# A change to a kernel

A Trainium2 kernel in raw Bass. Each change is traced through the code before it is run; then its result is given, and at the end why.

## The inputs

The reference program's inputs, by name, type and shape:

~~~text
x: float32 [32, 128, 512]
ctx_512: float32 [32, 128, 128]
g_xattn: float32 [1]
g_ffn: float32 [1]
L0_ffn_Wg1: float32 [8, 512]
L0_ffn_Wg2: float32 [8, 8]
L0_ffn_Wup: float32 [8, 256, 512]
L0_ffn_bup: float32 [8, 256]
L0_ffn_Wdown: float32 [8, 512, 256]
L0_ffn_bdown: float32 [8, 512]
~~~

## The kernel

This version passes the check below. Parts that the changes do not touch are left out, as marked.

~~~python
import concourse.bass as bass
from concourse import mybir
from contextlib import ExitStack
F32 = mybir.dt.float32
F32R = mybir.dt.float32r
BF16 = mybir.dt.bfloat16
I32 = mybir.dt.int32
U32 = mybir.dt.uint32
ALU = mybir.AluOpType
ACT = mybir.ActivationFunctionType
X_AXIS = mybir.AxisListType.X
P = 128
B, S, D = 32, 128, 512
KV, G, HD = 8, 4, 16
H = KV * G
E, HE = 8, 256
DC, HC = D // P, HE // P
# ... lines 18 to 35 stand in the diff
def wait(eng, sem, value):
    if not isinstance(value, int) or value > 0:
        eng.wait_ge(sem, value)
def pipeline(eng, step, steps, first, last, unroll):
    for s in range(first):
        step(s, s % unroll)
    with eng.Fori(0, (last - first) // unroll) as i:
        for u in range(unroll):
            step(i * unroll + (first + u), (first + u) % unroll)
# ... lines 45 to 52 stand in the diff
        for u in range(unroll):
# ... lines 54 to 62 stand in the diff
        def sb(name, shape, dt, stack=top):
            return stack.enter_context(nc.sbuf_tensor(name, shape, dt))
        def sem(name):
# ... lines 66 to 90 stand in the diff
        probs = sb("probs", [P, KV * G * S], F32, p1)
        o_sb = sb("o_sb", [P, G * S], F32, p1)
        x_res = [sb(f"x_res{i}", [P, D], F32, p1) for i in range(2)]
        z_t = sb("z_t", [P, D], F32, p1)
# ... lines 95 to 101 left out
        before = sb("before", [P, P], BF16, p1)
# ... lines 103 to 124 left out
        pos = sb("pos", [P, E], F32, p1)
        junk = sb("junk", [P, 3 * E], F32, p1)
# ... lines 127 to 173 stand in the diff
        bank_q, bank_a, bank_b, bank_c = (top.enter_context(nc.psum_tensor(f"bank_{n}", [P, 512], F32)) for n in "qabc")
        bank = [s_ps[:, 0:512], s_ps[:, 512:1024], st_ps[:, 0:512], st_ps[:, 512:1024],
                bank_q[:, :], bank_a[:, :], bank_b[:, :], bank_c[:, :]]
        const_ready = sem("const_ready")
        const_dma = sem("const_dma")
        gate_ready = sem("gate_ready")
# ... lines 180 to 186 left out
        qt_done, kt_done, qt_copied, kt_copied = sem("qt_done"), sem("kt_done"), sem("qt_copied"), sem("kt_copied")
# ... lines 188 to 197 left out
        top_done, idx_done, idxf_done, masks_done, m12_done, gap_done = (
            sem(n) for n in ("top_done", "idx_done", "idxf_done", "masks_done", "m12_done", "gap_done"))
        rank_done, pos_done, run_done, slot_done, sloti_done, slotall_done = (
            sem(n) for n in ("rank_done", "pos_done", "run_done", "slot_done", "sloti_done", "slotall_done"))
# ... lines 202 to 221 stand in the diff
        def ring2(b, p, per=16):
# ... lines 223 to 234 stand in the diff
                b, p = s - O_LOAD, (u - O_LOAD) % 2
                if valid(b):
                    wait(sp, n_done, b - 1)
                    sp.dma_start(x_in[p][:, :], x_d[bass.ds(b, 1), :, :].rearrange("a s d -> (a s) d")).then_inc(x_loaded[p], 16)
# ... lines 239 to 242 left out
                if valid(b):
                    wait(sp, z_done, b - 1)
                    wait(sp, res_stored[p], ring2(b - 2, p))
                    sp.dma_start(x_res[p][:, :], x_d[bass.ds(b, 1), :, :].rearrange("a s d -> (a s) d")).then_inc(res_loaded[p], 16)
                b = s - O_LOAD
                if valid(b):
# ... lines 249 to 306 stand in the diff
            def hold(i, n):
                wait(pool, held[i], n)
                g.tensor_tensor(tock[:, i:i + 1], tick[:, :], tick[:, :], ALU.mult).then_inc(held[i], 1)
            g.memset(ident_f[:, :], 0.0).then_inc(const_ready, 1)
# ... lines 311 to 315 left out
            g.memset(tick[:, :], 1.0).then_inc(const_ready, 1)
            g.memset(z_t[:, :], 0.0).then_inc(const_ready, 1)
            for i in range(RING):
# ... lines 319 to 333 stand in the diff
            g.affine_select(out=before[:, :], in_=before[:, :], compare_op=ALU.is_ge, fill=1.0, base=0,
                            pattern=[[-1, P]], channel_multiplier=1).then_inc(const_ready, 1)
            g.affine_select(out=tooth[:, :], in_=tooth[:, :], compare_op=ALU.is_ge, fill=0.0, base=-HD,
# ... lines 337 to 340 left out
            last = g.memset(v_aug[0][:, :].rearrange("p (k c) -> p k c", c=32)[:, :, HD:HD + 1], 1.0)
            for i in range(1, RING):
                last = g.memset(v_aug[i][:, :].rearrange("p (k c) -> p k c", c=32)[:, :, HD:HD + 1], 1.0)
            last.then_inc(const_ready, 1)
            def step(s, u):
# ... lines 346 to 362 left out
                if valid(b7):
                    pool.wait_ge(sloti_done, b7 + 1)
# ... lines 365 to 371 stand in the diff
                    wait(pool, n_done, b0)
# ... lines 373 to 400 stand in the diff
            act.dma_start(gates_raw[:, 0:1], gx_d.rearrange("(a n) -> a n", a=1).to_broadcast([P, 1])).then_inc(const_dma, 16)
            act.dma_start(gates_raw[:, 1:2], gf_d.rearrange("(a n) -> a n", a=1).to_broadcast([P, 1])).then_inc(const_dma, 16)
# ... lines 403 to 409 stand in the diff
                b1, p1_, r1 = s - O_NORM, (u - O_NORM) % 2, (u - O_NORM) % RING
                b3, p3_ = s - O_ST, (u - O_ST) % 2
# ... lines 412 to 446 left out
                if valid(b1):
                    act.wait_ge(kt_done, b1 + 1)
                    wait(act, st_done[1], 2 * (b1 - 4) + 2)
                    for i in range(2):
                        a.activation(k_t[r1][:, i * P:(i + 1) * P], bank_c[:, 0:P], ACT.Copy,
                                     scale=parity[:, i:i + 1]).then_inc(kt_copied, 1)
# ... lines 453 to 455 left out
                    o_out(b4, 1)
                if valid(b3):
# ... lines 458 to 471 stand in the diff
            a.activation(egap[:, :], gap_all[:, :], ACT.Exp).then_inc(exp2_done, 1)
            def tile_step(s, u, fresh):
# ... lines 474 to 479 left out
                if valid(t, TILES):
                    act.wait_ge(ft_done, t + 1)
                    wait(act, up_done, t - 1)
                    a.activation(zh[p][:, :], bank[p][:, :], ACT.Copy).then_inc(zh_done, 1)
# ... lines 484 to 497 stand in the diff
            v.tensor_scalar(parity[:, 0:1], parity[:, 1:2], -1.0, 1.0, ALU.mult, ALU.add).then_inc(parity_done, 1)
            dve.wait_ge(parity_done, 4)
# ... lines 500 to 505 left out
            def attend(b, q, grp):
                o = bank_b[:, :].rearrange("p (g k c) -> p g k c", g=G, c=32)
                dve.wait_ge(rden_done, 2 * b + grp + 1)
                if grp == 0:
                    wait(dve, scattered[q], ring4(b - RING, q, 32))
                v.tensor_tensor(
                    z[q][:, :].rearrange("p (k g d) -> p g k d", g=G, d=HD)[:, :, 4 * grp:4 * grp + 4, :],
# ... lines 513 to 518 stand in the diff
                b2, p2_ = s - O_S, (u - O_S) % 2
                b3, p3_ = s - O_ST, (u - O_ST) % 2
                b4, q4 = s - O_OUT, (u - O_OUT) % RING
                b5, p5_, q5 = s - O_GATE, (u - O_GATE) % 2, (u - O_GATE) % RING
                b6, p6_ = s - O_ROUTE, (u - O_ROUTE) % 2
                b7, p7_, q7 = s - O_SLOT, (u - O_SLOT) % 2, (u - O_SLOT) % RING
# ... lines 525 to 547 left out
                    attend(b5, q5, 1)
                if valid(b2):
# ... lines 550 to 557 stand in the diff
                    dve.wait_ge(res_done, b5 + 1)
                    v.bn_stats(st_o[:, :], x_res[p5_][:, :]).then_inc(o_stats, 1)
                if valid(b5):
                    dve.wait_ge(o_stats, b5 + 1)
# ... lines 562 to 569 stand in the diff
                    dve.wait_ge(lg2_done, b6 + 1)
# ... lines 571 to 614 left out
                if valid(b6):
                    dve.wait_ge(idxf_done, b6 + 1)
                    v.tensor_scalar(m1[p6_][:, :], e_diff[:, 0:E], idxf[:, 0:1], None,
# ... lines 618 to 677 stand in the diff
                if valid(t, TILES):
                    dve.wait_ge(hh_done, t + 1)
                    wait(dve, dn_done, t - 1)
# ... lines 681 to 689 left out
                if valid(t, TILES):
# ... lines 691 to 694 left out
                    wait(dve, tanh_done, t - 1)
                    v.tensor_tensor(u_sb[p][:, :], bank[2 + p][:, 0:HE], bup[:, bass.ds(e * HE, HE)],
# ... lines 697 to 703 stand in the diff
                    e = expert_of(dve, t) if fresh else expert[1]
                    if isinstance(t, int) and t == 0:
                        dve.wait_ge(bdn_loaded, 16)
                    dve.wait_ge(dn_done, t + 1)
# ... lines 708 to 730 stand in the diff
                b1, p1_ = s - O_NORM, (u - O_NORM) % 2
                b2, r2 = s - O_S, (u - O_S) % RING
                b3, p3_, r3 = s - O_ST, (u - O_ST) % 2, (u - O_ST) % RING
# ... lines 734 to 736 left out
                b7, p7_ = s - O_SLOT, (u - O_SLOT) % 2
# ... lines 738 to 828 left out
                if valid(b1):
# ... lines 830 to 835 left out
                    pe.wait_ge(n_done, b1 + 1)
                    if valid(b3):
                        pe.wait_ge(nmt_copied, b3 + 1)
# ... lines 839 to 845 stand in the diff
                    pe.wait_ge(z_done, b5 + 1)
                    if valid(b1):
                        pe.wait_ge(kt_copied, 2 * b1 + 2)
                    elif valid(b6):
                        pe.wait_ge(lg_copied, b6 + 1)
                    for c in range(DC):
                        last = t_.transpose(bank_c[:, P * c:P * c + P], z[q5][:, P * c:P * c + P], ident_f[:, :])
                    last.then_inc(zt_done, 1)
# ... lines 854 to 866 stand in the diff
                if valid(t, TILES):
                    pe.wait_ge(tile_loaded[r], ring4(t, r, 16))
                    for c in range(DC):
                        last = t_.transpose(bank[p][:, P * c:P * c + P], z_s[r][:, P * c:P * c + P], ident_f[:, :])
                    last.then_inc(ft_done, 1)
                t, p = s - 3, (u - 3) % 2
# ... lines 873 to 879 stand in the diff
                    pe.wait_ge(zl_done, t + 1)
                    o = bank[2 + p][:, 0:HE]
                    for c in range(DC):
                        cols = bass.ds(expert[0] * (DC * HE) + c * HE, HE)
                        t_.matmul(o, zh[p][:, P * c:P * c + P], w_hi[:, cols], start=(c == 0), stop=False)
                        t_.matmul(o, zh[p][:, P * c:P * c + P], w_lo[:, cols], start=False, stop=False)
                        last = t_.matmul(o, zl[p][:, P * c:P * c + P], w_hi[:, cols], start=False, stop=(c == DC - 1))
# ... lines 887 to 929 left out
~~~

## The check

Each version is built for the chip and then run in the instruction-level simulator with its race detector on. The run must end, and the outputs must be finite and agree with the reference within bounds. A version can fail by a data race, a semaphore race, a deadlock, NaN or inf, wrong values, a read of memory that it has not written, or a refusal by the build. The simulator fills memory that was never written with NaN and refuses most reads of bytes that still belong to an earlier tile.

## Change 1, to the kernel above

~~~diff
--- before.py
+++ after.py
@@ -18,18 +18,25 @@
 PAIRS = KV // 2
 ROWS32 = 2 * HD
 HALF = G * P
-REGION = P + B * S
-TILES = 2 * B * S // P + E - 1
-ROWS = E * REGION
+NA = 21
+NB = B - NA
+SPLIT = ((0, NA), (NA, NB))
+REGION = tuple(P + n * S for _, n in SPLIT)
+NTILES = tuple(2 * n + E - 1 for _, n in SPLIT)
+TILE0 = (0, NTILES[0])
+TILES = sum(NTILES)
+ROWS = tuple(E * n for n in REGION)
 WCHUNK = 512
 WCOLS = E * (DC * HE + HC * D)
 DOWN0 = E * DC * HE
 EPS = 1e-5
+TAB0 = 30
 O_LOAD, O_NORM, O_S, O_ST, O_OUT, O_GATE, O_ROUTE, O_SLOT = range(8)
 STEPS = B + O_SLOT
 LOOP0 = 12
-MIXLAG = 4
-MIXRING = 8
+YRING = 3
+RRING = 4
+MIX0 = NTILES[0] + 7
 RING = 4
 def valid(b, n=B):
     return not isinstance(b, int) or 0 <= b < n
@@ -45,8 +52,7 @@
     for s in range(last, steps):
         step(s, s % unroll)
 def tile_pipeline(eng, step):
-    first, unroll = 8, 16
-    last = first + (TILES - first) // unroll * unroll
+    first, last, unroll = 16, 48, 16
     for s in range(first):
         step(s, s % unroll, s == 0)
     with eng.Fori(0, (last - first) // unroll) as i:
@@ -54,9 +60,15 @@
             step(i * unroll + (first + u), u, u == 0)
     for s in range(last, TILES + 4):
         step(s, s % unroll, s == last)
+def split_at(b):
+    return isinstance(b, int) and b >= NA
+def part_of(t):
+    return 1 if isinstance(t, int) and t >= NTILES[0] else 0
+def mixed_at(s):
+    return [m for m in range(NA) if isinstance(s, int) and MIX0 + m * (TILES + 3 - MIX0) // (NA - 1) == s]
 def block_kernel(nc, x_d, ctx_d, gx_d, gf_d, wg1_d, wg2_d, w_d, bup_d, bdn_d, out_d):
-    slots_d = nc.dram_tensor("slots", (ROWS, D), F32, kind="Internal").ap()
-    y_d = nc.dram_tensor("expert_out", (TILES * P, D), F32, kind="Internal").ap()
+    slots_d = [nc.dram_tensor(f"slots{i}", (ROWS[i], D), F32, kind="Internal").ap() for i in range(2)]
+    y_d = [nc.dram_tensor(f"expert_out{i}", (NTILES[i] * P, D), F32, kind="Internal").ap() for i in range(2)]
     x2_d = nc.dram_tensor("x2_scratch", (B, S, D), F32, kind="Internal").ap()
     top = ExitStack()
     with top:
@@ -66,25 +78,42 @@
             return top.enter_context(nc.semaphore(name))
         slot_all = sb("slot_all", [P, 2 * B], F32)
         gap_all = sb("gap_all", [P, B], F32)
-        run = sb("run", [P, E], F32)
-        ebase = sb("ebase", [P, E], F32)
+        run = [sb(f"run{i}", [P, E], F32) for i in range(2)]
+        ebase = [sb(f"ebase{i}", [P, E], F32) for i in range(2)]
         tick = sb("tick", [P, 1], F32)
         tock = sb("tock", [P, 3], F32)
         ident_f = sb("ident_f", [P, P], F32)
-        iota_t = sb("iota_t", [P, TILES], F32)
+        iota_t = sb("iota_t", [P, NTILES[0]], F32)
         e_diff = sb("e_diff", [P, E * E], F32)
         gates = sb("gates", [P, 2], F32)
         gates_raw = sb("gates_raw", [P, 2], F32)
         p12 = ExitStack()
         w_hi = sb("w_hi", [P, WCOLS], F32R, p12)
         w_lo = sb("w_lo", [P, WCOLS], F32R, p12)
+        z_s = [sb(f"z_s{i}", [P, D], F32, p12) for i in range(RING)]
+        count = sb("count", [P, E], F32, p12)
+        ntile = sb("ntile", [P, E], F32, p12)
+        tend = sb("tend", [P, E], F32, p12)
+        row0 = sb("row0", [P, E], F32, p12)
+        past = sb("past", [P, NTILES[0] * E], F32, p12)
+        pastw = sb("pastw", [P, NTILES[0] * E], F32, p12)
+        tile_e = sb("tile_e", [P, NTILES[0]], F32, p12)
+        tile_r = sb("tile_r", [P, NTILES[0]], F32, p12)
+        tab_e = sb("tab_e", [P, TILES], I32, p12)
+        tab_r = sb("tab_r", [P, TILES], I32, p12)
+        upto = sb("upto", [P, E * E], F32, p12)
+        upton = sb("upton", [P, E * E], F32, p12)
+        live = sb("live", [P, NTILES[0]], F32, p12)
+        drop = sb("drop", [P, E + 1], F32, p12)
+        shift = sb("shift", [P, 2 * NA], F32, p12)
+        rows_f = sb("rows_f", [P, 2 * NA], F32, p12)
         p1 = ExitStack()
         z = [sb(f"z{i}", [P, D], F32, p1) for i in range(RING)]
         slot_i = [sb(f"slot_i{i}", [P, 2], I32, p1) for i in range(RING)]
         wst = sb("wst", [P, WCHUNK], F32, p1)
         x_in = [sb(f"x_in{i}", [P, D], F32, p1) for i in range(2)]
         c_in = [sb(f"c_in{i}", [P, P], F32, p1) for i in range(2)]
-        q_perm = [sb(f"q_perm{i}", [P, D], F32, p1) for i in range(2)]
+        q_perm = sb("q_perm", [P, D], F32, p1)
         v_aug = [sb(f"v_aug{i}", [P, KV * 32], F32, p1) for i in range(RING)]
         q_t = [sb(f"q_t{i}", [P, D], F32, p1) for i in range(RING)]
         k_t = [sb(f"k_t{i}", [P, 2 * P], F32, p1) for i in range(RING)]
@@ -127,47 +156,29 @@
         slot_f = sb("slot_f", [P, 2], F32, p1)
         p1.close()
         p23 = ExitStack()
-        r_in = [sb(f"r_in{i}", [P, D], F32, p23) for i in range(MIXRING)]
+        r_in = [sb(f"r_in{i}", [P, D], F32, p23) for i in range(RRING)]
+        y1 = [sb(f"y1_{i}", [P, D], F32, p23) for i in range(YRING)]
+        y2 = [sb(f"y2_{i}", [P, D], F32, p23) for i in range(YRING)]
         coef = [sb(f"coef{i}", [P, B], F32, p23) for i in range(2)]
         rows_all = sb("rows_all", [P, 2 * B], I32, p23)
         p2 = ExitStack()
         bup = sb("bup", [P, E * HE], F32, p2)
         bdn = sb("bdn", [P, E * D], F32, p2)
-        z_s = [sb(f"z_s{i}", [P, D], F32, p2) for i in range(RING)]
         zh = [sb(f"zh{i}", [P, D], F32R, p2) for i in range(2)]
         zl = [sb(f"zl{i}", [P, D], F32R, p2) for i in range(2)]
         u_sb = [sb(f"u_sb{i}", [P, HE], F32, p2) for i in range(2)]
         t_sb = [sb(f"t_sb{i}", [P, HE], F32, p2) for i in range(2)]
-        h_sb = [sb(f"h_sb{i}", [P, HE], F32, p2) for i in range(2)]
         hh = [sb(f"hh{i}", [P, HE], F32R, p2) for i in range(2)]
         hl = [sb(f"hl{i}", [P, HE], F32R, p2) for i in range(2)]
         y_sb = [sb(f"y_sb{i}", [P, D], F32, p2) for i in range(2)]
-        count = sb("count", [P, E], F32, p2)
-        ntile = sb("ntile", [P, E], F32, p2)
-        tend = sb("tend", [P, E], F32, p2)
-        row0 = sb("row0", [P, E], F32, p2)
-        past = sb("past", [P, TILES * E], F32, p2)
-        pastw = sb("pastw", [P, TILES * E], F32, p2)
-        tile_e = sb("tile_e", [P, TILES], F32, p2)
-        tile_r = sb("tile_r", [P, TILES], F32, p2)
-        tab_e = sb("tab_e", [P, TILES], I32, p2)
-        tab_r = sb("tab_r", [P, TILES], I32, p2)
-        upto = sb("upto", [P, E * E], F32, p2)
-        upton = sb("upton", [P, E * E], F32, p2)
-        live = sb("live", [P, TILES], F32, p2)
-        row_f = sb("row_f", [P, TILES], F32, p2)
-        drop = sb("drop", [P, E + 1], F32, p2)
-        shift = sb("shift", [P, 2 * B], F32, p2)
         egap = sb("egap", [P, B], F32, p2)
-        sden = sb("sden", [P, B], F32, p2)
         p2.close()
         p23.close()
         p12.close()
         p3 = ExitStack()
-        r_late = sb("r_late", [P, (B - MIXRING) * D], F32, p3)
-        g_idx = [sb(f"g_idx{i}", [P, 2], I32, p3) for i in range(MIXRING)]
-        y1 = [sb(f"y1_{i}", [P, D], F32, p3) for i in range(MIXRING)]
-        y2 = [sb(f"y2_{i}", [P, D], F32, p3) for i in range(MIXRING)]
+        r_late = [sb(f"r_late{i}", [P, D], F32, p3) for i in range(NB)]
+        y1_late = [sb(f"y1_late{i}", [P, D], F32, p3) for i in range(NB)]
+        y2_late = [sb(f"y2_late{i}", [P, D], F32, p3) for i in range(NB)]
         p3.close()
         s_ps = top.enter_context(nc.psum_tensor("s_ps", [P, 2 * HALF], F32))
         st_ps = top.enter_context(nc.psum_tensor("st_ps", [P, 2 * HALF], F32))
@@ -202,20 +213,24 @@
         scattered = [sem(f"scattered{i}") for i in range(RING)]
         phase1_over, phase2_over = sem("phase1_over"), sem("phase2_over")
         bup_loaded, bdn_loaded, scatter_over = sem("bup_loaded"), sem("bdn_loaded"), sem("scatter_over")
-        tab_step, tab_done, pads_done, exp2_done, coef_step = (
-            sem(n) for n in ("tab_step", "tab_done", "pads_done", "exp2_done", "coef_step"))
+        tab_step, pads_done, exp2_done, coef_step, rows_done = (
+            sem(n) for n in ("tab_step", "pads_done", "exp2_done", "coef_step", "rows_done"))
+        tab_done = [sem(f"tab_done{i}") for i in range(2)]
         tile_loaded = [sem(f"tile_loaded{i}") for i in range(RING)]
         ft_done, zh_done, zl_done, up_done, u_done, tanh_done, h_done = (
             sem(n) for n in ("ft_done", "zh_done", "zl_done", "up_done", "u_done", "tanh_done", "h_done"))
         ht_done, hh_done, hl_done, dn_done, y_done = (sem(n) for n in ("ht_done", "hh_done", "hl_done", "dn_done", "y_done"))
         y_stored = [sem(f"y_stored{i}") for i in range(2)]
-        held = [sem(f"held{i}") for i in range(3)]
-        gi_done = sem("gi_done")
-        y1_loaded = [sem(f"y1_loaded{i}") for i in range(MIXRING)]
-        y2_loaded = [sem(f"y2_loaded{i}") for i in range(MIXRING)]
-        r_loaded = [sem(f"r_loaded{i}") for i in range(MIXRING)]
-        mix1, mix2 = sem("mix1"), sem("mix2")
-        stored = [sem(f"stored{i}") for i in range(MIXRING)]
+        held = [sem(f"held{i}") for i in range(1)]
+        y1_loaded = [sem(f"y1_loaded{i}") for i in range(YRING)]
+        y2_loaded = [sem(f"y2_loaded{i}") for i in range(YRING)]
+        r_loaded = [sem(f"r_loaded{i}") for i in range(RRING)]
+        mix1, scaled, mix2 = sem("mix1"), sem("scaled"), sem("mix2")
+        stored = [sem(f"stored{i}") for i in range(RRING)]
+        y1_late_in = [sem(f"y1_late_in{i}") for i in range(NB)]
+        y2_late_in = [sem(f"y2_late_in{i}") for i in range(NB)]
+        r_late_in = [sem(f"r_late_in{i}") for i in range(NB)]
+        late1, late2, late_out = sem("late1"), sem("late2"), sem("late_out")
         def expert_of(eng, t):
             return eng.value_load(tab_e[0:1, bass.ds(t, 1)], min_val=0, max_val=E - 1)
         block = top.enter_context(nc.Block())
@@ -223,12 +238,6 @@
             return (b - p) * (per // 2) + per
         def ring4(b, q, per):
             return (b - q) * (per // 4) + per
-        def mixed(b, q):
-            return (b - q) * (16 // MIXRING) + 16
-        def residual(b):
-            if isinstance(b, int) and b < MIXRING:
-                return r_in[b][:, :]
-            return r_late[:, bass.ds(b * D - MIXRING * D, D)]
         @block.sync
         def _(sp):
             def step(s, u):
@@ -249,58 +258,80 @@
                     wait(sp, w_lo_done, b)
                     sp.dma_start(wst[:, :], w_d[bass.ds(b, 1), :, :].rearrange("a p n -> (a p) n")).then_inc(w_loaded, 16)
                 if isinstance(s, int) and s == 2:
-                    sp.wait_ge(const_ready, 22)
-                    sp.dma_start(slots_d.rearrange("(e r) d -> r e d", e=E)[0:P, :, :],
-                                 z_t[:, :].unsqueeze(1).to_broadcast([P, E, D])).then_inc(pads_done, 16)
+                    sp.wait_ge(const_ready, 24)
+                    for i in range(2):
+                        sp.dma_start(slots_d[i].rearrange("(e r) d -> r e d", e=E)[0:P, :, :],
+                                     z_t[:, :].unsqueeze(1).to_broadcast([P, E, D])).then_inc(pads_done, 16)
                 b, p = s - O_GATE, (u - O_GATE) % 2
                 if valid(b):
                     sp.wait_ge(res_done, b + 1)
                     sp.dma_start(x2_d[bass.ds(b, 1), :, :].rearrange("a s d -> (a s) d"), x_res[p][:, :]).then_inc(res_stored[p], 16)
-            pipeline(sp, step, STEPS, LOOP0, B, RING)
+            pipeline(sp, step, STEPS, LOOP0, NA + O_SLOT, RING)
+            sp.wait_ge(pads_done, 32)
+            for b in range(NA - RING, NA):
+                sp.wait_ge(scattered[b % RING], ring4(b, b % RING, 32))
+            sp.wait_ge(tab_done[0], 1)
+            def load_tile(t, r):
+                part = part_of(t)
+                row = sp.value_load(tab_r[0:1, bass.ds(t, 1)], min_val=0, max_val=ROWS[part] - P)
+                wait(sp, ft_done, t - RING + 1)
+                sp.dma_start(z_s[r][:, :], slots_d[part][bass.ds(row, P), :]).then_inc(tile_loaded[r], 16)
+            for t in range(RING):
+                load_tile(t, t)
             for p in range(2):
                 sp.wait_ge(res_stored[p], ring2(B - 2 + p, p))
             sp.drain().then_inc(phase1_over, 1)
             sp.wait_ge(phase1_over, 4)
-            sp.wait_ge(scatter_over, 1)
-            sp.wait_ge(pads_done, 16)
-            sp.wait_ge(tab_done, 1)
+            sp.dma_start(bup[:, :], bup_d.to_broadcast([P, E * HE])).then_inc(bup_loaded, 16)
+            sp.dma_start(bdn[:, :], bdn_d.to_broadcast([P, E * D])).then_inc(bdn_loaded, 16)
+            def load_residual(m):
+                wait(sp, stored[m % RRING], 16 * (m // RRING))
+                sp.dma_start(r_in[m % RRING][:, :], x2_d[m:m + 1, :, :].rearrange("a s d -> (a s) d")
+                             ).then_inc(r_loaded[m % RRING], 16)
             def tile_step(s, u, fresh):
                 t, r = s, u % RING
-                if valid(t, TILES):
-                    row = sp.value_load(tab_r[0:1, bass.ds(t, 1)], min_val=0, max_val=ROWS - P)
-                    wait(sp, ft_done, t - RING + 1)
-                    sp.dma_start(z_s[r][:, :], slots_d[bass.ds(row, P), :]).then_inc(tile_loaded[r], 16)
-                    if isinstance(t, int) and t == 1:
-                        sp.dma_start(bup[:, :], bup_d.to_broadcast([P, E * HE])).then_inc(bup_loaded, 16)
-                    if isinstance(t, int) and t == 3:
-                        sp.dma_start(bdn[:, :], bdn_d.to_broadcast([P, E * D])).then_inc(bdn_loaded, 16)
-                q = s - (TILES + 4 - MIXRING)
-                if isinstance(s, int) and q >= 0:
-                    load_residual(q, q)
+                if valid(t, TILES) and not (isinstance(t, int) and t < RING):
+                    if isinstance(t, int) and t == NTILES[0]:
+                        sp.wait_ge(tab_done[1], 1)
+                    load_tile(t, r)
                 t, p = s - 4, u % 2
                 if valid(t, TILES):
+                    part = part_of(t)
                     sp.wait_ge(y_done, t + 1)
-                    sp.dma_start(y_d[bass.ds(t * P, P), :], y_sb[p][:, :]).then_inc(y_stored[p], 16)
-            def load_residual(b, q):
-                sp.dma_start(residual(b), x2_d[bass.ds(b, 1), :, :].rearrange("a s d -> (a s) d")).then_inc(r_loaded[q], 16)
+                    sp.dma_start(y_d[part][bass.ds((t - TILE0[part]) * P, P), :], y_sb[p][:, :]).then_inc(y_stored[p], 16)
+                if isinstance(s, int) and s >= 48 and s < 48 + RRING:
+                    if s == 48:
+                        sp.wait_ge(scatter_over, 1)
+                    load_residual(s - 48)
+                for m in mixed_at(s - 2 if isinstance(s, int) else s):
+                    store_mixed(m)
+                for m in mixed_at(s - 3 if isinstance(s, int) else s):
+                    if m + RRING < NA:
+                        load_residual(m + RRING)
+            def store_mixed(m):
+                sp.wait_ge(mix2, m + 1)
+                sp.dma_start(out_d[m:m + 1, :, :].rearrange("a s d -> (a s) d"), r_in[m % RRING][:, :]
+                             ).then_inc(stored[m % RRING], 16)
             tile_pipeline(sp, tile_step)
             for p in range(2):
                 last = TILES - 1 - (TILES - 1 - p) % 2
                 sp.wait_ge(y_stored[p], ring2(last, p))
             sp.drain().then_inc(phase2_over, 1)
             sp.wait_ge(phase2_over, 5)
-            def mix_step(s, q):
-                b = s + MIXRING
-                if valid(b):
-                    sp.wait_ge(r_loaded[q], mixed(s, q))
-                    load_residual(b, q)
-                b, q = s - MIXLAG, (q - MIXLAG) % MIXRING
-                if valid(b):
-                    sp.wait_ge(mix2, b + 1)
-                    sp.dma_start(out_d[bass.ds(b, 1), :, :].rearrange("a s d -> (a s) d"), residual(b)).then_inc(stored[q], 16)
-            pipeline(sp, mix_step, B + MIXLAG, 2 * MIXRING, B - MIXRING, MIXRING)
-            for q in range(MIXRING):
-                sp.wait_ge(stored[q], mixed(B - MIXRING + q, q))
+            for i in range(NB):
+                sp.dma_start(r_late[i][:, :], x2_d[NA + i:NA + i + 1, :, :].rearrange("a s d -> (a s) d")
+                             ).then_inc(r_late_in[i], 16)
+            for s in (TILES + 4, TILES + 5):
+                for m in mixed_at(s - 2):
+                    store_mixed(m)
+            for i in range(NB):
+                sp.wait_ge(late2, i + 1)
+                sp.dma_start(out_d[NA + i:NA + i + 1, :, :].rearrange("a s d -> (a s) d"), r_late[i][:, :]
+                             ).then_inc(late_out, 16)
+            for q in range(RRING):
+                last = NA - 1 - (NA - 1 - q) % RRING
+                sp.wait_ge(stored[q], 16 * (last // RRING + 1))
+            sp.wait_ge(late_out, 16 * NB)
         @block.gpsimd
         def _(pool):
             g = nc.gpsimd
@@ -319,15 +350,16 @@
                 g.memset(v_aug[i][:, :], 0.0).then_inc(const_ready, 1)
             g.memset(nm_parts[:, :], 0.0).then_inc(const_ready, 1)
             g.memset(tooth[:, :], 1.0).then_inc(const_ready, 1)
-            g.iota(ebase[:, :], [[REGION, E]], base=P, channel_multiplier=0,
-                   allow_small_or_imprecise_dtypes=True).then_inc(const_ready, 1)
-            g.iota(run[:, :], [[REGION, E]], base=P, channel_multiplier=0,
-                   allow_small_or_imprecise_dtypes=True).then_inc(const_ready, 1)
-            g.iota(iota_t[:, :], [[1, TILES]], base=0, channel_multiplier=0,
+            for i in range(2):
+                g.iota(ebase[i][:, :], [[REGION[i], E]], base=P, channel_multiplier=0,
+                       allow_small_or_imprecise_dtypes=True).then_inc(const_ready, 1)
+                g.iota(run[i][:, :], [[REGION[i], E]], base=P, channel_multiplier=0,
+                       allow_small_or_imprecise_dtypes=True).then_inc(const_ready, 1)
+            g.iota(iota_t[:, :], [[1, NTILES[0]]], base=0, channel_multiplier=0,
                    allow_small_or_imprecise_dtypes=True).then_inc(const_ready, 1)
             g.iota(e_diff[:, :], [[-1, E], [1, E]], base=0, channel_multiplier=0,
                    allow_small_or_imprecise_dtypes=True).then_inc(const_ready, 1)
-            pool.wait_ge(const_ready, 18)
+            pool.wait_ge(const_ready, 20)
             for m in (ident_f, ident_b):
                 g.affine_select(out=m[:, :], in_=m[:, :], compare_op=ALU.not_equal, fill=1.0, base=0,
                                 pattern=[[-1, P]], channel_multiplier=1).then_inc(const_ready, 1)
@@ -365,7 +397,7 @@
                     hold(0, b7)
                     for j in range(2):
                         g.indirect_dma_start(
-                            out=slots_d, out_offset=bass.IndirectOffsetOnAxis(ap=slot_i[q7][:, j:j + 1], axis=0),
+                            out=slots_d[int(split_at(b7))], out_offset=bass.IndirectOffsetOnAxis(ap=slot_i[q7][:, j:j + 1], axis=0),
                             in_=z[q7][:, :], in_offset=None).then_inc(scattered[q7], 16)
                 if valid(b0):
                     pool.wait_ge(n_mv, b0 + 1)
@@ -373,28 +405,39 @@
                     g.tensor_tensor(ve_n[:, :], mv_n[:, 1:2], eps[:, :], ALU.add).then_inc(n_ve, 1)
                     pool.wait_ge(n_ve, b0 + 1)
                     g.tensor_tensor(rs_n[:, :], ve_n[:, :], minus_half[:, :], ALU.pow).then_inc(n_rs, 1)
-            pipeline(pool, step, STEPS, LOOP0, B, RING)
+            pipeline(pool, step, STEPS, LOOP0, NA + O_SLOT, RING)
             for q in range(RING):
                 pool.wait_ge(scattered[q], ring4(B - RING + q, q, 32))
             pool.drain().then_inc(scatter_over, 1)
+            pool.wait_ge(rows_done, 1)
+            for p in range(2):
+                last = NTILES[0] - 1 - (NTILES[0] - 1 - p) % 2
+                pool.wait_ge(y_stored[p], ring2(last, p))
+            def gather(m):
+                for j, (y, done, read) in enumerate(((y1, y1_loaded, mix1), (y2, y2_loaded, mix2))):
+                    wait(pool, read, m - YRING + 1)
+                    g.indirect_dma_start(out=y[m % YRING][:, :], out_offset=None, in_=y_d[0],
+                                         in_offset=bass.IndirectOffsetOnAxis(
+                                             ap=rows_all[:, 2 * m + j:2 * m + j + 1], axis=0)
+                                         ).then_inc(done[m % YRING], 16)
+            for m in range(NA + YRING - 1):
+                if m < NA:
+                    gather(m)
+                n = m - YRING + 1
+                if n >= 0:
+                    pool.wait_ge(mix1, n + 1)
+                    pool.wait_ge(scaled, n + 1)
+                    g.tensor_tensor(r_in[n % RRING][:, :], r_in[n % RRING][:, :], y2[n % YRING][:, :],
+                                    ALU.add).then_inc(mix2, 1)
             pool.drain().then_inc(phase2_over, 1)
             pool.wait_ge(phase2_over, 5)
-            def mix_step(s, q):
-                b = s
-                if isinstance(b, int) and b < MIXRING:
-                    idx = rows_all[:, 2 * b:2 * b + 2]
-                else:
-                    pool.wait_ge(mix2, b - MIXRING + 1)
-                    hold(1, b - MIXRING)
-                    g.tensor_copy(g_idx[q][:, :], rows_all[:, bass.ds(b * 2, 2)]).then_inc(gi_done, 1)
-                    pool.wait_ge(gi_done, b - MIXRING + 1)
-                    hold(2, b - MIXRING)
-                    idx = g_idx[q][:, :]
-                for j, (y, done) in enumerate(((y1[q], y1_loaded[q]), (y2[q], y2_loaded[q]))):
-                    g.indirect_dma_start(out=y[:, :], out_offset=None, in_=y_d,
-                                         in_offset=bass.IndirectOffsetOnAxis(ap=idx[:, j:j + 1], axis=0)
-                                         ).then_inc(done, 16)
-            pipeline(pool, mix_step, B, 2 * MIXRING, B, MIXRING)
+            pool.wait_ge(rows_done, 2)
+            for i in range(NB):
+                for j, (y, done) in enumerate(((y1_late, y1_late_in), (y2_late, y2_late_in))):
+                    g.indirect_dma_start(out=y[i][:, :], out_offset=None, in_=y_d[1],
+                                         in_offset=bass.IndirectOffsetOnAxis(
+                                             ap=rows_all[:, 2 * (NA + i) + j:2 * (NA + i) + j + 1], axis=0)
+                                         ).then_inc(done[i], 16)
         @block.scalar
         def _(act):
             a = nc.scalar
@@ -403,7 +446,7 @@
             act.dma_start(wg1[:, :], wg1_d).then_inc(const_dma, 16)
             act.dma_start(wg2[:, :], wg2_d).then_inc(const_dma, 16)
             act.wait_ge(const_dma, 64)
-            act.wait_ge(const_ready, 22)
+            act.wait_ge(const_ready, 24)
             a.activation(gates[:, :], gates_raw[:, :], ACT.Tanh).then_inc(gate_ready, 1)
             act.wait_ge(gate_ready, 1)
             def step(s, u):
@@ -458,14 +501,14 @@
                     exps(b3, 0, 1)
                 if valid(b5):
                     if isinstance(b5, int) and b5 == 0:
-                        act.wait_ge(pads_done, 16)
+                        act.wait_ge(pads_done, 32)
                     act.wait_ge(zt_done, b5 + 1)
                     wait(act, lg1_done, b5)
                     a.activation(z_t[:, :], bank_c[:, :], ACT.Copy).then_inc(zt_copied, 1)
                 if valid(s):
                     act.wait_ge(w_loaded, 16 * (s + 1))
                     a.activation(w_hi[:, bass.ds(s * WCHUNK, WCHUNK)], wst[:, :], ACT.Copy).then_inc(w_hi_done, 1)
-            pipeline(act, step, STEPS, LOOP0, B, RING)
+            pipeline(act, step, STEPS, LOOP0, NA + O_SLOT, RING)
             act.wait_ge(gap_done, B)
             act.drain().then_inc(phase1_over, 1)
             act.wait_ge(phase1_over, 4)
@@ -484,14 +527,20 @@
                 t, p = s - 2, (u - 2) % 2
                 if valid(t, TILES):
                     act.wait_ge(u_done, t + 1)
-                    wait(act, h_done, t - 1)
+                    wait(act, ht_done, t - 1)
                     a.activation(t_sb[p][:, :], u_sb[p][:, :], ACT.Tanh, scale=0.5).then_inc(tanh_done, 1)
+                for m in mixed_at(s):
+                    if m == 0:
+                        act.wait_ge(coef_step, 1)
+                    act.wait_ge(y2_loaded[m % YRING], 16 * (m // YRING + 1))
+                    a.activation(y2[m % YRING][:, :], y2[m % YRING][:, :], ACT.Copy,
+                                 scale=coef[1][:, m:m + 1]).then_inc(scaled, 1)
             tile_pipeline(act, tile_step)
             act.drain().then_inc(phase2_over, 1)
         @block.vector
         def _(dve):
             v = nc.vector
-            dve.wait_ge(const_ready, 22)
+            dve.wait_ge(const_ready, 24)
             dve.wait_ge(parity_done, 2)
             v.tensor_reduce(parity[:, 1:2], tooth[:, :], X_AXIS, ALU.add).then_inc(parity_done, 1)
             dve.wait_ge(parity_done, 3)
@@ -513,6 +562,73 @@
                     o[:, :, :, 0:HD],
                     rden[:, :].rearrange("p (g k) -> p g k", g=G).unsqueeze(3).to_broadcast([P, G, 4, HD]),
                     ALU.mult).then_inc(att_done, 1)
+            link = [0]
+            def step_of(ins):
+                link[0] += 1
+                ins.then_inc(tab_step, 1)
+            def then(ins):
+                step_of(ins)
+                dve.wait_ge(tab_step, link[0])
+            def tables(part, n):
+                first, nb = SPLIT[part]
+                nt, t0 = NTILES[part], TILE0[part]
+                pv_ = past[:, 0:nt * E].rearrange("p (t e) -> p t e", e=E)
+                pw_ = pastw[:, 0:nt * E].rearrange("p (t e) -> p t e", e=E)
+                if n == 0:
+                    dve.wait_ge(run_done, first + nb)
+                    then(v.tensor_tensor(count[:, :], run[part][:, :], ebase[part][:, :], ALU.subtract))
+                    ov = past[:, 0:E * nb].rearrange("p (e i) -> p e i", e=E)
+                    step_of(v.tensor_scalar(upto[:, :], e_diff[:, :], 0.0, None, ALU.is_le))
+                    then(v.scalar_tensor_tensor(ov, count[:, :].unsqueeze(2).to_broadcast([P, E, nb]), 1.0 / P,
+                                                iota_t[:, 0:nb].unsqueeze(1).to_broadcast([P, E, nb]),
+                                                ALU.mult, ALU.is_gt))
+                    then(v.tensor_reduce(ntile[:, :], ov, X_AXIS, ALU.add))
+                if n == 1:
+                    un = upton[:, :].rearrange("p (e i) -> p e i", e=E)
+                    step_of(v.memset(drop[:, E:E + 1], 0.0))
+                    then(v.tensor_tensor(un, upto[:, :].rearrange("p (e i) -> p e i", e=E),
+                                         ntile[:, :].unsqueeze(1).to_broadcast([P, E, E]), ALU.mult))
+                    then(v.tensor_reduce(tend[:, :], un, X_AXIS, ALU.add))
+                    then(v.scalar_tensor_tensor(row0[:, :], tend[:, :], float(-P), run[part][:, :], ALU.mult, ALU.add))
+                    step_of(v.tensor_copy(drop[:, 0:1], row0[:, 0:1]))
+                    then(v.tensor_tensor(drop[:, 1:E], row0[:, 1:E], row0[:, 0:E - 1], ALU.subtract))
+                if n == 2:
+                    then(v.tensor_tensor(pv_, iota_t[:, 0:nt].unsqueeze(2).to_broadcast([P, nt, E]),
+                                         tend[:, :].unsqueeze(1).to_broadcast([P, nt, E]), ALU.is_ge))
+                    step_of(v.tensor_tensor(pw_, pv_, drop[:, 1:E + 1].unsqueeze(1).to_broadcast([P, nt, E]), ALU.mult))
+                    then(v.tensor_reduce(tile_e[:, 0:nt], pv_, X_AXIS, ALU.add))
+                if n == 3:
+                    step_of(v.tensor_scalar(live[:, 0:nt], tile_e[:, 0:nt], float(E), None, ALU.is_lt))
+                    then(v.tensor_reduce(tile_r[:, 0:nt], pw_, X_AXIS, ALU.add))
+                    then(v.scalar_tensor_tensor(tile_r[:, 0:nt], iota_t[:, 0:nt], float(P), tile_r[:, 0:nt],
+                                                ALU.mult, ALU.add))
+                    v.scalar_tensor_tensor(tab_r[:, t0:t0 + nt], tile_r[:, 0:nt], row0[:, 0:1], live[:, 0:nt], ALU.add,
+                                           ALU.mult).then_inc(tab_done[part], 1)
+                    v.tensor_scalar(tab_e[:, t0:t0 + nt], tile_e[:, 0:nt], float(E - 1), None,
+                                    ALU.min).then_inc(tab_done[part], 1)
+                if n == 4:
+                    dve.wait_ge(slotall_done, first + nb)
+                    cols = slice(2 * first, 2 * (first + nb))
+                    bv = pastw[:, 0:2 * nb * E].rearrange("p (n e) -> p n e", e=E)
+                    then(v.tensor_tensor(bv, slot_all[:, cols].unsqueeze(2).to_broadcast([P, 2 * nb, E]),
+                                         ebase[part][:, :].unsqueeze(1).to_broadcast([P, 2 * nb, E]), ALU.is_ge))
+                    then(v.tensor_tensor(bv, bv, drop[:, 0:E].unsqueeze(1).to_broadcast([P, 2 * nb, E]), ALU.mult))
+                    then(v.tensor_reduce(shift[:, 0:2 * nb], bv, X_AXIS, ALU.add))
+                    if part == 0:
+                        step_of(v.tensor_tensor(rows_f[:, cols], slot_all[:, cols], shift[:, 0:2 * nb], ALU.subtract))
+                    else:
+                        v.tensor_tensor(rows_all[:, cols], slot_all[:, cols], shift[:, 0:2 * nb],
+                                        ALU.subtract).then_inc(rows_done, 1)
+                if n == 5:
+                    v.tensor_copy(rows_all[:, 0:2 * NA], rows_f[:, 0:2 * NA]).then_inc(rows_done, 1)
+                if n == 6:
+                    dve.wait_ge(exp2_done, 1)
+                    then(v.tensor_scalar(coef[0][:, :], egap[:, :], 1.0, None, ALU.add))
+                    then(v.reciprocal(coef[0][:, :], coef[0][:, :]))
+                if n == 7:
+                    dve.wait_ge(gate_ready, 1)
+                    then(v.tensor_scalar(coef[0][:, :], coef[0][:, :], gates[:, 1:2], None, ALU.mult))
+                    v.tensor_tensor(coef[1][:, :], coef[0][:, :], egap[:, :], ALU.mult).then_inc(coef_step, 1)
             def step(s, u):
                 b0, p0_ = s - O_LOAD, (u - O_LOAD) % 2
                 b1, p1_ = s - O_NORM, (u - O_NORM) % 2
@@ -550,8 +666,8 @@
                     maxima(1)
                 if valid(b1):
                     dve.wait_ge(n_rs, b1 + 1)
-                    wait(dve, qt_done, b1 - 1)
-                    v.tensor_scalar(q_perm[p1_][:, :].rearrange("s (g k d) -> s k g d", g=G, d=HD),
+                    wait(dve, qt_done, b1)
+                    v.tensor_scalar(q_perm[:, :].rearrange("s (g k d) -> s k g d", g=G, d=HD),
                                     x_in[p1_][:, :].rearrange("s (k g d) -> s k g d", g=G, d=HD),
                                     mv_n[:, 0:1], rs_n[:, :], ALU.subtract, ALU.mult).then_inc(n_done, 1)
                 if valid(b5):
@@ -562,8 +678,9 @@
                 if valid(b7):
                     dve.wait_ge(rank_done, b7 + 1)
                     wait(dve, run_done, b7)
-                    v.tensor_tensor(pos[:, :], bank_b[:, 0:E], run[:, :], ALU.add).then_inc(pos_done, 1)
-                    v.tensor_tensor(run[:, :], run[:, :], bank_b[:, E:2 * E], ALU.add).then_inc(run_done, 1)
+                    so_far = run[int(split_at(b7))][:, :]
+                    v.tensor_tensor(pos[:, :], bank_b[:, 0:E], so_far, ALU.add).then_inc(pos_done, 1)
+                    v.tensor_tensor(so_far, so_far, bank_b[:, E:2 * E], ALU.add).then_inc(run_done, 1)
                 if valid(b5):
                     v.bn_aggr(mv_o[:, :], st_o[:, :]).then_inc(o_mv, 1)
                 if valid(b6):
@@ -618,60 +735,19 @@
                                     ALU.is_equal).then_inc(masks_done, 1)
                     v.tensor_scalar(m2[p6_][:, :], e_diff[:, 0:E], idxf[:, 1:2], None,
                                     ALU.is_equal).then_inc(masks_done, 1)
-            pipeline(dve, step, STEPS, LOOP0, B, RING)
+                if isinstance(s, int) and s >= TAB0 and s - TAB0 < 5:
+                    tables(0, s - TAB0)
+            pipeline(dve, step, STEPS, LOOP0, NA + O_SLOT, RING)
             dve.wait_ge(run_done, B)
             dve.wait_ge(w_lo_done, B)
             dve.drain().then_inc(phase1_over, 1)
             dve.wait_ge(phase1_over, 4)
-            link = [0]
-            def step_of(ins):
-                link[0] += 1
-                ins.then_inc(tab_step, 1)
-            def then(ins):
-                step_of(ins)
-                dve.wait_ge(tab_step, link[0])
-            then(v.tensor_tensor(count[:, :], run[:, :], ebase[:, :], ALU.subtract))
-            ov = past[:, 0:E * B].rearrange("p (e i) -> p e i", e=E)
-            step_of(v.tensor_scalar(upto[:, :], e_diff[:, :], 0.0, None, ALU.is_le))
-            then(v.scalar_tensor_tensor(ov, count[:, :].unsqueeze(2).to_broadcast([P, E, B]), 1.0 / P,
-                                        iota_t[:, 0:B].unsqueeze(1).to_broadcast([P, E, B]), ALU.mult, ALU.is_gt))
-            then(v.tensor_reduce(ntile[:, :], ov, X_AXIS, ALU.add))
-            un = upton[:, :].rearrange("p (e i) -> p e i", e=E)
-            step_of(v.memset(drop[:, E:E + 1], 0.0))
-            then(v.tensor_tensor(un, upto[:, :].rearrange("p (e i) -> p e i", e=E),
-                                 ntile[:, :].unsqueeze(1).to_broadcast([P, E, E]), ALU.mult))
-            then(v.tensor_reduce(tend[:, :], un, X_AXIS, ALU.add))
-            then(v.scalar_tensor_tensor(row0[:, :], tend[:, :], float(-P), run[:, :], ALU.mult, ALU.add))
-            step_of(v.tensor_copy(drop[:, 0:1], row0[:, 0:1]))
-            step_of(v.tensor_tensor(drop[:, 1:E], row0[:, 1:E], row0[:, 0:E - 1], ALU.subtract))
-            pv_ = past[:, :].rearrange("p (t e) -> p t e", e=E)
-            pw_ = pastw[:, :].rearrange("p (t e) -> p t e", e=E)
-            then(v.tensor_tensor(pv_, iota_t[:, :].unsqueeze(2).to_broadcast([P, TILES, E]),
-                                 tend[:, :].unsqueeze(1).to_broadcast([P, TILES, E]), ALU.is_ge))
-            step_of(v.tensor_tensor(pw_, pv_, drop[:, 1:E + 1].unsqueeze(1).to_broadcast([P, TILES, E]), ALU.mult))
-            then(v.tensor_reduce(tile_e[:, :], pv_, X_AXIS, ALU.add))
-            step_of(v.tensor_scalar(live[:, :], tile_e[:, :], float(E), None, ALU.is_lt))
-            then(v.tensor_reduce(tile_r[:, :], pw_, X_AXIS, ALU.add))
-            then(v.scalar_tensor_tensor(row_f[:, :], iota_t[:, :], float(P), tile_r[:, :], ALU.mult, ALU.add))
-            v.scalar_tensor_tensor(tab_r[:, :], row_f[:, :], row0[:, 0:1], live[:, :], ALU.add,
-                                   ALU.mult).then_inc(tab_done, 1)
-            v.tensor_scalar(tab_e[:, :], tile_e[:, :], float(E - 1), None, ALU.min).then_inc(tab_done, 1)
-            bv = pastw[:, 0:2 * B * E].rearrange("p (n e) -> p n e", e=E)
-            then(v.tensor_tensor(bv, slot_all[:, :].unsqueeze(2).to_broadcast([P, 2 * B, E]),
-                                 ebase[:, :].unsqueeze(1).to_broadcast([P, 2 * B, E]), ALU.is_ge))
-            then(v.tensor_tensor(bv, bv, drop[:, 0:E].unsqueeze(1).to_broadcast([P, 2 * B, E]), ALU.mult))
-            then(v.tensor_reduce(shift[:, :], bv, X_AXIS, ALU.add))
-            then(v.tensor_tensor(rows_all[:, :], slot_all[:, :], shift[:, :], ALU.subtract))
-            dve.wait_ge(exp2_done, 1)
-            then(v.tensor_scalar(sden[:, :], egap[:, :], 1.0, None, ALU.add))
-            then(v.reciprocal(sden[:, :], sden[:, :]))
-            dve.wait_ge(gate_ready, 1)
-            then(v.tensor_scalar(coef[0][:, :], sden[:, :], gates[:, 1:2], None, ALU.mult))
-            v.tensor_tensor(coef[1][:, :], coef[0][:, :], egap[:, :], ALU.mult).then_inc(coef_step, 1)
-            dve.wait_ge(tab_done, 2)
+            dve.wait_ge(tab_done[0], 2)
             expert = [None, None]
             def tile_step(s, u, fresh):
                 expert[1] = expert[0]
+                if isinstance(s, int) and s - 2 == NTILES[0]:
+                    dve.wait_ge(tab_done[1], 2)
                 if valid(s - 2, TILES):
                     expert[0] = expert_of(dve, s - 2)
                 t, p = s - 3, (u - 3) % 2
@@ -697,7 +773,7 @@
                                     ALU.add).then_inc(u_done, 1)
                     dve.wait_ge(tanh_done, t + 1)
                     wait(dve, ht_done, t - 1)
-                    v.scalar_tensor_tensor(h_sb[p][:, :], t_sb[p][:, :], 1.0, u_sb[p][:, :], ALU.add,
+                    v.scalar_tensor_tensor(t_sb[p][:, :], t_sb[p][:, :], 1.0, u_sb[p][:, :], ALU.add,
                                            ALU.mult).then_inc(h_done, 1)
                 t, p = s - 3, (u - 3) % 2
                 if valid(t, TILES):
@@ -708,23 +784,34 @@
                     wait(dve, y_stored[p], ring2(t - 2, p))
                     v.scalar_tensor_tensor(y_sb[p][:, :], bank[6 + p][:, :], 0.5, bdn[:, bass.ds(e * D, D)],
                                            ALU.mult, ALU.add).then_inc(y_done, 1)
+                if isinstance(s, int) and 5 <= s < 8:
+                    tables(0, s)
+                if isinstance(s, int) and 8 <= s < 13:
+                    tables(1, s - 8)
+                for m in mixed_at(s):
+                    if m == 0:
+                        dve.wait_ge(coef_step, 1)
+                    dve.wait_ge(r_loaded[m % RRING], 16 * (m // RRING + 1))
+                    dve.wait_ge(y1_loaded[m % YRING], 16 * (m // YRING + 1))
+                    v.scalar_tensor_tensor(r_in[m % RRING][:, :], y1[m % YRING][:, :], coef[0][:, m:m + 1],
+                                           r_in[m % RRING][:, :], ALU.mult, ALU.add).then_inc(mix1, 1)
             tile_pipeline(dve, tile_step)
             dve.drain().then_inc(phase2_over, 1)
-            def mix_step(s, q):
-                b = s
-                dve.wait_ge(r_loaded[q], mixed(b, q))
-                dve.wait_ge(y1_loaded[q], mixed(b, q))
-                v.scalar_tensor_tensor(residual(b), y1[q][:, :], coef[0][:, bass.ds(b, 1)], residual(b),
-                                       ALU.mult, ALU.add).then_inc(mix1, 1)
-                dve.wait_ge(mix1, b + 1)
-                dve.wait_ge(y2_loaded[q], mixed(b, q))
-                v.scalar_tensor_tensor(residual(b), y2[q][:, :], coef[1][:, bass.ds(b, 1)], residual(b),
-                                       ALU.mult, ALU.add).then_inc(mix2, 1)
-            pipeline(dve, mix_step, B, MIXRING, B, MIXRING)
+            dve.wait_ge(phase2_over, 5)
+            for i in range(NB):
+                m = NA + i
+                dve.wait_ge(r_late_in[i], 16)
+                dve.wait_ge(y1_late_in[i], 16)
+                v.scalar_tensor_tensor(r_late[i][:, :], y1_late[i][:, :], coef[0][:, m:m + 1], r_late[i][:, :],
+                                       ALU.mult, ALU.add).then_inc(late1, 1)
+                dve.wait_ge(late1, i + 1)
+                dve.wait_ge(y2_late_in[i], 16)
+                v.scalar_tensor_tensor(r_late[i][:, :], y2_late[i][:, :], coef[1][:, m:m + 1], r_late[i][:, :],
+                                       ALU.mult, ALU.add).then_inc(late2, 1)
         @block.tensor
         def _(pe):
             t_ = nc.tensor
-            pe.wait_ge(const_ready, 22)
+            pe.wait_ge(const_ready, 24)
             pe.wait_ge(const_dma, 64)
             pe.wait_ge(pick_done, 2)
             def step(s, u):
@@ -839,7 +926,7 @@
                     elif valid(b2):
                         pe.wait_ge(qt_copied, b2 + 1)
                     for g_ in range(G):
-                        last = t_.transpose(bank_q[:, P * g_:P * g_ + P], q_perm[p1_][:, P * g_:P * g_ + P], ident_f[:, :])
+                        last = t_.transpose(bank_q[:, P * g_:P * g_ + P], q_perm[:, P * g_:P * g_ + P], ident_f[:, :])
                     last.then_inc(qt_done, 1)
                 scores(3)
                 if valid(b5):
@@ -854,13 +941,15 @@
                 if valid(b4):
                     pe.wait_ge(att_done, 2 * b4 + 1)
                     rows_back(b4, 1)
-            pipeline(pe, step, STEPS, LOOP0, B, RING)
+            pipeline(pe, step, STEPS, LOOP0, NA + O_SLOT, RING)
             pe.drain().then_inc(phase1_over, 1)
             pe.wait_ge(phase1_over, 4)
-            pe.wait_ge(tab_done, 2)
+            pe.wait_ge(tab_done[0], 2)
             expert = [None, None]
             def tile_step(s, u, fresh):
                 expert[1] = expert[0]
+                if isinstance(s, int) and s - 2 == NTILES[0]:
+                    pe.wait_ge(tab_done[1], 2)
                 if valid(s - 2, TILES):
                     expert[0] = expert_of(pe, s - 2)
                 t, p, r = s - 1, (u - 1) % 2, (u - 1) % RING
@@ -873,7 +962,7 @@
                 if valid(t, TILES):
                     pe.wait_ge(h_done, t + 1)
                     for c in range(HC):
-                        last = t_.transpose(bank[4 + p][:, P * c:P * c + P], h_sb[p][:, P * c:P * c + P], ident_f[:, :])
+                        last = t_.transpose(bank[4 + p][:, P * c:P * c + P], t_sb[p][:, P * c:P * c + P], ident_f[:, :])
                     last.then_inc(ht_done, 1)
                 t, p = s - 2, (u - 2) % 2
                 if valid(t, TILES):
~~~

### Trace

1. The diff, hunk by hunk.
- Constants: NA=21, NB=11, REGION=(2816,1536), NTILES=(49,29), TILES=78, MIX0=56.
- `tile_pipeline`: 16/48/16. `slots_d`, `y_d`: one DRAM tensor per part.
- SBUF: `run`/`ebase` doubled; `z_s` and the tables into p12; `q_perm` single; `y1`/`y2` rings of 3 and `r_in` of 4 in p23; `h_sb`, `sden` gone; late buffers in p3.
- Semaphores: `tab_done` pair, `rows_done`, `scaled`, late ones.
- sync: two pad DMAs, early tile loads, residual loads and stores in phase 2, late stores.
- gpsimd: two more iotas, scatter by part, gathers and an add in phase 2, late gathers.
- scalar: `pads_done` 32, `ht_done` for tanh, scaling of `y2`.
- vector: `tables`, `q_perm` wait, in-place `t_sb`, mixing, late mixing.
- tensor: `q_perm`, `t_sb`, `tab_done` waits.

2. Space in phase 2, rounding each tensor to 32 bytes.
- top: 256+128+64+64+32+32+512+224+256+32+32 = 1632.
- p12: 131072 weights, 8192 `z_s`, 128, 3136 `past`/`pastw`, 448, 640, 512, 224, 64, 384 = 144800.
- p23: 8192+6144+6144+256+256 = 20992.
- p2: 8192+16384+8192+2048+2048+4096+4096+128 = 45184.
- Sum 212608. The Trainium skill's SBUF page leaves about 208 KiB. It fits by about 200 bytes.

Phase 1 has about 66,400 bytes left for p1; the printed p1 tensors take about 58.9 KB, and the rest are left out, so that total cannot be formed. p3 takes 67584 bytes, inside the weights.

3. Loop ranges. `pipeline(..., NA + O_SLOT)` loops s=12..27, so symbolic b7 = s-7 ends at 20 and `split_at` returns False correctly; s=28 is a plain integer with b7=21. The tile loop covers s=16..47, so symbolic t is at most 47 < 49 and part 0 is right. `mixed_at` gives 56 + m*25//20: m=0 at 56, m=4 at 61, m=19 at 79, m=20 at 81. The last step is 81, so every m runs; sync stores m=19 at s=81 and m=20 in the extra pair (82, 83).

4. Constants. Two iotas are added: 18 becomes 20 and 22 becomes 24. `pads_done` gets 16 from each of two DMAs, and ACT waits 32 before overwriting `z_t`. These agree.

5. Does memory of p1 get reused while scatters run? `phase1_over` has sp, act, dve and pe, not Pool, and sync no longer waits `scatter_over` before `bup`. Pool's late scatters read `z` (p1 bytes 0..8191) and `slot_i` (8192..8319). `r_in` takes exactly 0..8191, and its first load comes after `sp.wait_ge(scatter_over, 1)` at s=48. `y1` starts at 8192, written by Pool gathers after Pool's own `scattered` waits. `coef` starts at 20480 and `bup` at 20992, beyond both. The overlap is guarded.

6. Early tile loads. For b=17, q=1, sync waits 16*8+32 = 160 on `scattered[1]`, five pairs of 16. Could b=21's scatter fill that count? `z[1]` for b=21 is written only after `wait(dve, scattered[q], ring4(b - RING, q, 32))`, also 160, so it cannot be in flight. `z_s` is in p12, not in p1. Part 1 tiles start at t=49, after the `scatter_over` wait at s=48 and `tab_done[1]`. Dead tiles read row 0, a zero pad written for both parts; live tiles start at or above their region's pad and end at `run`.

7. `tables`. Part 0 runs at s=30..34: `run_done >= 21` was produced at s=27. Each `then` waits the full `link` count, so the `step_of` writes of `upto`, `drop[:, E:E+1]`, `pw_` and `live` are covered before their readers. `rows_f` is written without a wait, but the vector drain and `phase1_over >= 4` precede its read at tile step 5. Sizes: 336 columns of `bv` fit in 392. For part 1 at s=8..12, `live` and `tile_e` are reused after `tab_done[0] >= 2`. It writes columns 49..77 of `tab_r` and `tab_e`; vector and tensor wait `tab_done[1] >= 2` at s=51. `rows_all` columns 42..63 are signalled by `rows_done` 2.

8. `q_perm` single: vector waits `qt_done >= b1`, so transpose b1-1 is over before the write. That transpose belongs to tensor's preceding step; its printed waits, `n_done` of its own batch and `nmt_copied` or `qt_copied`, ask for nothing from vector's next write. Some lines between are left out; no printed edge closes a cycle.

9. `t_sb` in place. ACT's tanh for t waits `ht_done >= t-1`, so tensor has read tile t-2, and `h_done` came before that. `u_done >= t+1`, awaited just before, needs tensor's step t+2, past its transposes of t-2 at step t+1. Neither race nor cycle.

10. Mixing, by hand. Pool waits `y_stored[0] >= 48*8+16 = 400` and `y_stored[1]` for t=47 at 384. Store t=50 needs `y_done` after vector's wait on the store of 48, so 400 cannot be met early. Pool issues gathers 0, 1, 2, then adds n=0 on `mix1 >= 1` and `scaled >= 1`; gather 3 then finds `mix1` and `mix2` at 1. ACT scales `y2` after `y2_loaded`, and vector updates `r_in` after `r_loaded` and `y1_loaded`. Each ring slot has at most one load in flight. Pool's adds touch only SBUF here.

11. Deadlock through sync? It waits `mix2 >= m+1` at s_m+2. Vector at s_m needs residual m, loaded at s_(m-4)+3 = s_m-2, since four m's are exactly 5 steps apart. The store of m-4 is issued at s_m-3. The `y_stored` count vector wants at s_m comes from sync's step s_m-1. m=20 (s=81) has its load at 79. The chain moves.

12. Late phase. All five engines reach `phase2_over`; Pool does so after its last add, vector and tensor after their last weight or tile use. `r_late` and the late `y` buffers lie in the first 67584 bytes of the weights, so `r_in` for m=20, `coef` and `rows_all` survive. `y_d[1]` is complete through sync's final `y_stored` waits. Final `stored` counts: q=0 gets six stores, 96. `late_out` waits all 176.

13. Weighing. No printed line leaves a fault. The riskiest new access is reuse of `z` and `slot_i` bytes by `r_in` and `y1` while scatters run; the `scatter_over` wait at s=48 and Pool's own waits close it. What remains is the tight space, about 200 bytes in phase 2 and an unseen rest in phase 1. The forecast is a pass.

Verdict before the run: it passes the check (chance of passing: 82 in 100).

### Result

The version passed the check. It also gave the right result on a Trainium2 chip.

## Why change 1 passed

A near version failed with a data race:

~~~text
RaceCondition: Single-core race (core 0)
WRITE(r_in0) without proper synchronization with prior op READ(z0) that updates scattered0 to 256, but this WRITE only waited on scattered0 >= 224. Both are SDMA packets (numbered per (queue, engine) ring, over the whole run, in the order their producers registered them): prior is packets on SWDGE queue 0 (qPoolDynamic) engines 0,1,2,3,4,5,6,7,8,9,10,11,12,13,14,15 (#57 on engine 0); current is packets on HWDGE queue of SP (qSPDynamicHW) engines 0,1,2,3,4,5,6,7,8,9,10,11,12,13,14,15 (#258 on engine 0): different DMA queues, and nothing but a waited semaphore orders packets across queues. Remed [cut]
[cut]
~~~

From that version to this one:

~~~diff
--- before.py
+++ after.py
@@ -294,5 +294,4 @@
                     if isinstance(t, int) and t == NTILES[0]:
                         sp.wait_ge(tab_done[1], 1)
-                        sp.wait_ge(scatter_over, 1)
                     load_tile(t, r)
                 t, p = s - 4, u % 2
@@ -302,4 +301,6 @@
                     sp.dma_start(y_d[part][bass.ds((t - TILE0[part]) * P, P), :], y_sb[p][:, :]).then_inc(y_stored[p], 16)
                 if isinstance(s, int) and s >= 48 and s < 48 + RRING:
+                    if s == 48:
+                        sp.wait_ge(scatter_over, 1)
                     load_residual(s - 48)
                 for m in mixed_at(s - 2 if isinstance(s, int) else s):
~~~

The easiest place to break is the reuse of phase 1 bytes. `phase1_over` counts sync, scalar, vector and tensor, not Pool, so Pool's last scatters may still read `z` when phase 2 starts. `r_in` is the first buffer of `p23` and `z` the first of `p1`, so `r_in[0]` lies on `z[0]`. Sync writes it with `load_residual(s - 48)` at s = 48. The lines `if s == 48:` and `sp.wait_ge(scatter_over, 1)` stand before it; Pool raises `scatter_over` after waiting each `scattered[q]`, 256 for ring 0.

The near version waited `scatter_over` only under `t == NTILES[0]`, at step 49, one step after residual 0. Its message names that pair: WRITE(r_in0) against READ(z0), which takes `scattered0` to 256, with only 224 waited. Batch 28 gives 28*8+32 = 256. The 224 is batch 24, likely reached through vector's wait in `attend` for batch 28 and then `phase1_over`. Moving the wait to step 48 covers the residual loads and still precedes the part 1 tile loads at step 49. The deciding rule, that only a waited semaphore orders packets across DMA queues, is in the message; the skill's DMA page agrees that the ordering a kernel author has is the completion semaphore.

The trace in hindsight. The forecast was right. Step 5 decided it: it found `z` and `r_in` on the same bytes 0..8191, noted that Pool is absent from `phase1_over`, and closed the overlap with the wait at s=48. That is the wait the near version placed one step too late, at step 49. Recounted, the sums hold: 212608 bytes in phase 2, mixing steps 56 to 81, waits of 160, 400 and 384.



Step 2 could not total phase 1 and step 8 rested partly on left-out lines between printed waits; the pass settles both doubts, the space and a cycle over the single `q_perm`. The trace named no fault.

To carry over. When a phase barrier leaves out one engine and later buffers reuse its bytes, find the first write to those bytes in issue order and check that the wait for that engine's last DMA reads stands before it, not merely before some later load.
